# A change to a kernel

A Trainium2 kernel in raw Bass. Each change is traced through the code before it is run; then its result is given, and at the end why.

## The inputs

From the reference program:

~~~python
kernel_name = 'mk_hybrid_d2_jaxref_r4_56f1ab'
~~~

The reference program's inputs, by name, type and shape:

~~~text
L0_attn_a_x: float32 [1, 4096, 256]
L0_attn_a_W_qkv: float32 [768, 256]
L0_attn_a_W_o: float32 [256, 256]
L0_attn_b_W_Q: float32 [256, 256]
L0_attn_b_W_K: float32 [256, 256]
L0_attn_b_W_V: float32 [256, 256]
L0_attn_b_W_O: float32 [256, 256]
L0_ffn_W_exp: float32 [256, 1024]
L0_ffn_b_exp: float32 [1024]
L0_ffn_up_weights: float32 [10, 512, 2, 2]
L0_ffn_up_bias: float32 [1024]
L0_ffn_down_weights: float32 [10, 512, 2, 2]
L0_ffn_W_con: float32 [1024, 256]
L0_ffn_b_con: float32 [256]
L0_ffn_down_bias: float32 [256]
L1_attn_a_Wq: float32 [256, 1024]
L1_attn_a_Wk: float32 [256, 1024]
L1_attn_a_Wv: float32 [256, 1024]
L1_attn_a_Wo: float32 [1024, 256]
L1_attn_a_bo: float32 [256]
L1_attn_b_Wq: float32 [256, 256]
L1_attn_b_bq: float32 [256]
L1_attn_b_Wdown: float32 [256, 64]
L1_attn_b_bdown: float32 [64]
L1_attn_b_Wup: float32 [64, 512]
L1_attn_b_bup: float32 [512]
L1_attn_b_Wout: float32 [256, 256]
L1_attn_b_bout: float32 [256]
L1_ffn_w_gate: int32 [768, 256]
L1_ffn_w_up: int32 [768, 256]
L1_ffn_w_down: int32 [256, 768]
~~~

## The kernel

This version passes the check below. Parts that the changes do not touch are left out, as marked.

~~~python
from contextlib import ExitStack
import concourse.bass as bass
from concourse import mybir
F32 = mybir.dt.float32
BF16 = mybir.dt.bfloat16
I32 = mybir.dt.int32
ACT = mybir.ActivationFunctionType
ALU = mybir.AluOpType
AX = mybir.AxisListType
P = 128
BANK = 512
S = 4096
D = 256
DK = D // P
# ... lines 15 to 17 left out
CHUNK = 512
TPC = CHUNK // P
CHUNKS = S // CHUNK
# ... lines 21 to 25 left out
DMA = 16
class Head:
    def __init__(self, turn, r):
        self.turn, self.r = turn, r
    def at(self, per_head, c):
        return self.turn * (3 * per_head) + (self.r * per_head + c)
    def past(self, per_head, c):
        return self.at(per_head, c + 1)
# ... lines 34 to 49 left out
def begin_at_one(sp, *semaphores):
    for s in semaphores:
        sp.sem_inc(s, 1)
# ... lines 53 to 65 left out
def attention(nc, sem, tag, q_parts, k_parts, v_cols_dram, heads_out, consts, beside=None):
# ... lines 67 to 71 left out
    work = [sum(job[2] for job in jobs[:j + 1]) for j in range(len(jobs))]
# ... lines 73 to 76 left out
    with ExitStack() as ctx:
        def sb(name, shape, dt):
            return ctx.enter_context(nc.sbuf_tensor(f"{tag}_{name}", shape, dt))
        def ps(name, shape):
            return ctx.enter_context(nc.psum_tensor(f"{tag}_{name}", shape, F32))
# ... lines 82 to 101 left out
        exp_ready = sem(f"{tag}_exp_ready")
# ... lines 103 to 284 left out
        self.turn, self.r = turn, parity
    def at(self, per_chunk, c):
        return self.turn * (2 * per_chunk) + (self.r * per_chunk + c)
    def past(self, per_chunk, c):
        return self.at(per_chunk, c + 1)
# ... lines 290 to 299 left out
def each_chunk(eng, ahead, work, before=None, ready=nothing):
    def step(n):
        if before:
            before(n.next())
        work(n, lambda: ahead(n.next()))
    if before:
        before(Chunk(0, 0))
    ahead(Chunk(0, 0))
    ready()
    with eng.Fori(0, CHUNKS // 2 - 1) as turn:
        for r in range(2):
            step(Chunk(turn, r))
    step(Chunk(CHUNKS // 2 - 1, 0))
    work(Chunk(CHUNKS // 2 - 1, 1), nothing)
def two_ahead(eng, load, work, load_once=nothing):
# ... lines 315 to 322 left out
class Stage:
    def __init__(self, nc, sem, ctx, tag):
        self.nc, self.ctx, self.tag, self.new_sem = nc, ctx, tag, sem
    def sb(self, name, shape, dt=F32):
        return self.ctx.enter_context(self.nc.sbuf_tensor(f"{self.tag}_{name}", shape, dt))
    def ps(self, name, shape):
        return self.ctx.enter_context(self.nc.psum_tensor(f"{self.tag}_{name}", shape, F32))
    def sem(self, name):
        return self.new_sem(f"{self.tag}_{name}")
def by_chunk(x):
    return x.rearrange("(n t p) d -> n p t d", t=TPC, p=P)
class Normed:
    def __init__(self, st, x, ident):
        self.st, self.nc, self.x, self.ident = st, st.nc, by_chunk(x), ident
        self.raw = st.sb("raw", [P, 2, TPC, D])
        self.normed = st.sb("normed", [P, TPC, D])
# ... lines 339 to 343 left out
        self.xt = st.sb("xt", [P, 2, DK, CHUNK])
        self.turned_ps = st.ps("turned_ps", [P, DK, CHUNK])
# ... lines 346 to 351 left out
        self.normed_ready = st.sem("normed_ready")
        self.turned_ready = st.sem("turned_ready")
        self.xt_ready = st.sem("xt_ready")
        self.from_one = (self.normed_ready, self.turned_ready, self.xt_ready)
# ... lines 356 to 360 left out
    def power(self, pool, n):
        pool.wait_ge(self.variance_ready, n.at(1, 1))
        pool.tensor_tensor(self.inverse[:, :], self.variance[:, :], self.power_of[:, :],
                           ALU.pow).then_inc(self.inverse_ready, 1)
# ... lines 365 to 386 left out
    def turn(self, pe, n):
        pe.wait_ge(self.normed_ready, n.past(TPC, TPC))
        pe.wait_ge(self.xt_ready, n.past(DK, 0))
        for k in range(DK):
            for t in range(TPC):
                done = pe.transpose(self.turned_ps[:, k, t * P:(t + 1) * P], self.normed[:, t, k * P:(k + 1) * P],
                                    self.ident[:, :])
            done.then_inc(self.turned_ready, 1)
    def copy(self, act, n):
        for k in range(DK):
            act.wait_ge(self.turned_ready, n.past(DK, k + 1))
            self.nc.scalar.copy(self.xt[:, n.parity, k, :], self.turned_ps[:, k, :]).then_inc(self.xt_ready, 1)
def turn_weights(nc, sem, tag, ident, matrices):
    pieces = []
    for src, dst, factor in matrices:
        rows, cols = src.shape
# ... lines 403 to 406 left out
    with ExitStack() as ctx:
        st = Stage(nc, sem, ctx, tag)
        N = 4
        raw = [st.sb(f"raw{i}", [P, D]) for i in range(N)]
        raw_int = [st.sb(f"raw_int{i}", [P, D], I32) for i in range(N)]
        turned = st.sb("turned", [P, N, DK, P])
        turned_ps = st.ps("turned_ps", [P, N, BANK])
        piece_loaded = [st.sem(f"piece_loaded{i}") for i in range(N)]
        dequantised, turned_ready, copied = st.sem("dequantised"), st.sem("turned_ready"), st.sem("copied")
# ... lines 416 to 462 left out
def project(nc, sem, tag, x, ident, q_parts, k_parts, v_cols_dram, weights, rotary=None):
    with ExitStack() as ctx:
        st = Stage(nc, sem, ctx, tag)
        front = Normed(st, x, ident)
        wq, wk, wv = (st.sb(n, [P, DK, D]) for n in ("wq", "wk", "wv"))
# ... lines 468 to 479 left out
        v_ps = st.ps("v_ps", [P, 2, BANK])
        w_loaded, w_made = st.sem("w_loaded"), st.sem("w_made")
# ... lines 482 to 484 left out
        v_ready, v_read = st.sem("v_ready"), st.sem("v_read")
# ... lines 486 to 507 left out
            def work(n, load_later):
                sp.wait_ge(front.normed_ready, n.past(TPC, TPC))
                load_later(table=False)
                sp.wait_ge(v_read, n.at(2, 4))
                sp.dma_start(v_cols_dram.rearrange("h p (n t) c -> n p h (t c)", t=TPC)[n.index],
                             v_tiles[:, :, :, :].rearrange("p h t c -> p h (t c)")).then_inc(v_stored, DMA)
                for u, (kind, m) in enumerate(UNITS):
                    b = u % 2
                    sp.wait_ge(cut_done[b], n.past(2, u // 2 + 1))
                    sp.sem_inc(passed[2], 1)
                    dst = (q_parts, k_parts)[kind].rearrange("a (m p) (n s) -> n m p a s", p=P, s=CHUNK)[n.index][m]
                    sp.dma_start(dst, parts[:, b]).then_inc(parts_stored[b], DMA)
                if partner_w:
                    sp.wait_ge(pair_read, n.at(4, 6))
                    load_later(values=False)
# ... lines 523 to 553 left out
            def work(n, ahead_next):
                ahead_next()
                cut(pool, n, 1)
            each_chunk(pool, lambda n: front.power(pool, n), work)
        @block.tensor
        def _(pe):
            def weights_ready():
                pe.wait_ge(w_loaded, W_LOADS)
                if W_MADE:
                    pe.wait_ge(w_made, W_MADE)
            def work(n, ahead_next):
                xt = front.xt[:, n.parity]
                pe.wait_ge(front.xt_ready, n.past(DK, DK))
                for i in range(2):
                    pe.wait_ge(v_read, n.at(2, i + 1))
                    for j in range(2):
                        t = 2 * i + j
                        for k in range(DK):
                            done = pe.matmul(v_ps[:, i, j * D:(j + 1) * D], xt[:, k, t * P:(t + 1) * P], wv[:, k, :],
                                             start=k == 0, stop=k == DK - 1)
                    done.then_inc(v_ready, 1)
                for u in range(4):
                    if u == 3:
                        ahead_next()
                    pair(n, u, xt)
# ... lines 579 to 589 left out
        def _(act):
            act.wait_ge(v_tiles_set, 2)
            act.sem_inc(pair_read, 2)
            act.sem_inc(v_read, 2)
            def work(n, ahead_next):
                act.wait_ge(v_stored, n.past(DMA, 0))
                for i in range(2):
                    act.wait_ge(v_ready, n.at(2, i + 1))
                    nc.scalar.copy(v_tiles[:, :, 2 * i:2 * i + 2, 0:HD].rearrange("p h t c -> p t h c"),
                                   v_ps[:, i, :].rearrange("p (t h c) -> p t h c", t=2, h=H)).then_inc(v_read, 1)
                if not partner_w:
                    for u in range(4):
                        b = u % 2
                        if u == 3:
                            ahead_next()
                        act.wait_ge(pair_ready, n.at(4, u + 1))
                        act.wait_ge(cut_done[b], n.past(2, u // 2))
                        nc.scalar.copy(value[:, b], pair_ps[:, b, 0, :]).then_inc(pair_read, 1)
                else:
                    ahead_next()
            each_chunk(act, lambda n: front.copy(act, n), work)
        @block.vector
        def _(dve):
            def make_partners():
                dve.wait_ge(w_loaded, W_LOADS)
# ... lines 615 to 617 left out
            def work(n, ahead_next):
                for u, (kind, m) in enumerate(UNITS):
                    b = u % 2
                    if partner_w:
                        dve.wait_ge(pair_ready, n.at(4, u + 1))
                        dve.wait_ge(cut_done[b], n.past(2, u // 2))
                        if u == 0:
                            dve.wait_ge(table_loaded[n.parity], n.turn * 2 * DMA + (n.r // 2 + 1) * 2 * DMA)
                        for i, rot in enumerate((rot_a, rot_b)):
                            table = cos_sin[:, n.parity, i, :]
                            done = nc.vector.tensor_tensor(rot[:, b], pair_ps[:, b, i, :], table, ALU.mult)
                        done.then_inc(pair_read, 1)
                    if u == 2:
                        ahead_next()
                    if u != 1:
                        cut(dve, n, u)
            dve.wait_ge(v_tiles_set, 2)
            each_chunk(dve, lambda n: front.finish_normalise(dve, n), work, before=lambda n: front.find_moments(dve, n),
                       ready=make_partners if partner_w else nothing)
def merge_heads(nc, sem, tag, x, x_out, heads_out, w_out):
    with ExitStack() as ctx:
        st = Stage(nc, sem, ctx, tag)
# ... lines 640 to 642 left out
        rows = st.sb("rows", [P, 2, DK, CHUNK])
# ... lines 644 to 648 left out
        y_ps = st.ps("y_ps", [P, 2, BANK])
        w_loaded, spread_set = st.sem("w_loaded"), st.sem("spread_set")
# ... lines 651 to 658 left out
        def _(sp):
            begin_at_one(sp, scaled_ready, spread_ready, y_added, *y_stored)
            def load_weights():
                sp.dma_start(w[:, :, :], w_out.rearrange("(k p) n -> p k n", p=P)).then_inc(w_loaded, DMA)
            def load(n, attended=True, residual=True):
                full = loaded[n.parity]
                if attended:
                    cut = heads_out.rearrange("h r (n s) -> n h r s", s=CHUNK)[n.index]
                    for m in range(DK):
                        sp.dma_start(rows[:, n.parity, m, :], cut[m * H // 2:(m + 1) * H // 2, 0:HD, :]).then_inc(full, DMA)
# ... lines 669 to 671 left out
            def work(n, load_later):
                sp.wait_ge(scaled_ready, n.past(DK, DK))
                load_later(residual=False)
                sp.wait_ge(y_added, n.past(2, 2))
                sp.dma_start(by_chunk(x_out)[n.index], y[:, n.parity]).then_inc(y_stored[n.parity], DMA)
                load_later(attended=False)
            two_ahead(sp, load, work, load_weights)
            for b in range(2):
                sp.wait_ge(y_stored[b], 1 + CHUNKS // 2 * DMA)
# ... lines 681 to 692 left out
        def _(pe):
# ... lines 694 to 700 left out
            def work(n, ahead_next):
                pe.wait_ge(scaled_ready, n.past(DK, DK))
                pe.wait_ge(y_added, n.past(2, 0))
                for i in range(2):
                    if i == 1:
                        ahead_next()
                    for j in range(2):
                        t = 2 * i + j
                        for m in range(DK):
                            done = pe.matmul(y_ps[:, i, j * D:(j + 1) * D], scaled[:, n.parity, m, t * P:(t + 1) * P],
                                             w[:, m, :], start=m == 0, stop=m == DK - 1)
                    done.then_inc(y_ready, 1)
            each_chunk(pe, ahead, work, ready=lambda: pe.wait_ge(w_loaded, DMA))
        @block.vector
        def _(dve):
# ... lines 716 to 723 left out
            def work(n, ahead_next):
                ahead_next()
                dve.wait_ge(y_stored[n.parity], 1 + n.turn * DMA + n.r // 2 * DMA)
                dve.wait_ge(x_loaded[n.parity], n.turn * DMA + (n.r // 2 + 1) * DMA)
                for i in range(2):
                    dve.wait_ge(y_ready, n.at(2, i + 1))
                    nc.vector.tensor_tensor(y[:, n.parity, 2 * i:2 * i + 2, :].rearrange("p t d -> p (t d)"), y_ps[:, i, :],
                                            raw[:, n.parity, 2 * i:2 * i + 2, :].rearrange("p t d -> p (t d)"),
                                            ALU.add).then_inc(y_added, 1)
            each_chunk(dve, ahead, work)
def feed_forward(nc, sem, tag, x, x_out, ident, hidden, w_in, w_gate, w_down, in_bias=None, out_biases=()):
    M = hidden // P
    gated = w_gate is not None
    with ExitStack() as ctx:
        st = Stage(nc, sem, ctx, tag)
        front = Normed(st, x, ident)
# ... lines 740 to 749 left out
        y_ps = st.ps("y_ps", [P, 2, BANK])
        w_loaded, bias_added = st.sem("w_loaded"), st.sem("bias_added")
# ... lines 752 to 767 left out
        def _(sp):
            begin_at_one(sp, y_added, *y_stored, *front.from_one)
            def load_weights():
                with nc.allow_non_contiguous_dma(reason="1024 bias values by partition"):
                    for dst, src in loads:
                        sp.dma_start(dst, src).then_inc(w_loaded, DMA)
            def work(n, load_later):
                sp.wait_ge(y_added, n.past(2, 2))
                sp.dma_start(by_chunk(x_out)[n.index], y[:, n.parity]).then_inc(y_stored[n.parity], DMA)
                load_later()
            two_ahead(sp, lambda n: front.load(sp, n), work, load_weights)
            for b in range(2):
                sp.wait_ge(y_stored[b], 1 + CHUNKS // 2 * DMA)
        @block.gpsimd
        def _(pool):
            front.start_power(pool)
            def add_biases():
                pool.wait_ge(w_loaded, W_LOADS)
                pool.tensor_tensor(bias_out[:, 0, :], bias_out[:, 0, :], bias_out[:, 1, :], ALU.add).then_inc(bias_added, 1)
                pool.wait_ge(bias_added, 1)
            def work(n, ahead_next):
                ahead_next()
                if out_biases:
                    pool.wait_ge(front.normed_ready, n.past(TPC, TPC))
                    flat_x = front.raw[:, n.parity].rearrange("p (i t) d -> p i (t d)", i=2)
                    for i in range(2):
                        pool.tensor_tensor(flat_x[:, i, :], flat_x[:, i, :], bias_out[:, 0, :], ALU.add).then_inc(biased, 1)
                        pool.wait_ge(biased, n.at(2, i + 1))
            each_chunk(pool, lambda n: front.power(pool, n), work, ready=add_biases if out_biases else nothing)
        @block.tensor
        def _(pe):
            def work(n, ahead_next):
                xt = front.xt[:, n.parity]
                pe.wait_ge(front.xt_ready, n.past(DK, DK))
                for m in range(M):
                    pe.wait_ge(act_ready, n.at(M, m + 1))
                    for g, w in enumerate((wg, wi) if gated else (wi,)):
                        for k in range(DK):
                            done = pe.matmul(up_ps[:, m % 2, g, :], w[:, k, m * P:(m + 1) * P], xt[:, k, :],
                                             start=k == 0, stop=k == DK - 1)
                    done.then_inc(up_ready, 1)
                ahead_next()
                pe.wait_ge(y_added, n.past(2, 0))
                for i in range(2):
                    for j in range(2):
                        t = 2 * i + j
                        for m in range(M):
                            if i == 0 and j == 0:
                                pe.wait_ge(act_ready, n.at(M, m + 3))
                            done = pe.matmul(y_ps[:, i, j * D:(j + 1) * D], act_t[:, m, t * P:(t + 1) * P], wd[:, m, :],
                                             start=m == 0, stop=m == M - 1)
                    done.then_inc(y_ready, 1)
            each_chunk(pe, lambda n: front.turn(pe, n), work, ready=lambda: pe.wait_ge(w_loaded, W_LOADS))
        @block.scalar
        def _(act):
            act.sem_inc(act_ready, 2)
            def work(n, ahead_next):
                for m in range(M):
                    act.wait_ge(up_ready, n.at(M, m + 1))
                    if gated:
                        act.wait_ge(act_ready, n.at(M, m + 1))
                        nc.scalar.activation(silu_t[:, m % 2, :], up_ps[:, m % 2, 0, :], ACT.Silu).then_inc(silu_ready, 1)
                    else:
                        nc.scalar.activation(act_t[:, m, :], up_ps[:, m % 2, 0, :], ACT.Gelu,
                                             bias=bias_in[:, m:m + 1]).then_inc(act_ready, 1)
                ahead_next()
            each_chunk(act, lambda n: front.copy(act, n), work, ready=lambda: act.wait_ge(w_loaded, W_LOADS))
        @block.vector
        def _(dve):
            def work(n, ahead_next):
                for m in range(M if gated else 0):
                    if m == M - 2:
                        ahead_next()
                    dve.wait_ge(silu_ready, n.at(M, m + 1))
                    nc.vector.tensor_tensor(act_t[:, m, :], up_ps[:, m % 2, 1, :], silu_t[:, m % 2, :],
                                            ALU.mult).then_inc(act_ready, 1)
                if not gated:
                    ahead_next()
                if out_biases:
                    dve.wait_ge(biased, n.at(2, 2))
                dve.wait_ge(y_stored[n.parity], 1 + n.turn * DMA + n.r // 2 * DMA)
                for i in range(2):
                    dve.wait_ge(y_ready, n.at(2, i + 1))
                    nc.vector.tensor_tensor(y[:, n.parity, 2 * i:2 * i + 2, :].rearrange("p t d -> p (t d)"), y_ps[:, i, :],
                                            front.raw[:, n.parity, 2 * i:2 * i + 2, :].rearrange("p t d -> p (t d)"),
                                            ALU.add).then_inc(y_added, 1)
            each_chunk(dve, lambda n: front.normalise(dve, n), work)
# ... lines 855 to 861 stand in the diff
        st = Stage(nc, sem, ctx, tag)
        front = Normed(st, x, ident)
# ... lines 864 to 888 stand in the diff
            def work(n, load_later):
# ... lines 890 to 908 stand in the diff
                xt = front.xt[:, n.parity]
                pe.wait_ge(front.xt_ready, n.past(DK, DK))
                for t in range(TPC):
                    if t == 3:
                        ahead_next()
                    for f in range(HALVES):
                        pe.wait_ge(phi_ready, n.at(TPC * HALVES, HALVES * t + f + 1))
                        for k in range(DK):
# ... lines 917 to 991 stand in the diff
        st = Stage(nc, sem, ctx, tag)
        front = Normed(st, x, ident)
# ... lines 994 to 1000 stand in the diff
        bias_all = st.sb("bias_all", [P, 2 * D])
        low = st.sb("low", [P, 2, CHUNK])
        phi = st.sb("phi", [P, 2, PAIRS, CHUNK])
        z, over = st.sb("z", [P, CHUNK]), st.sb("over", [P, CHUNK])
        y = st.sb("y", [P, 2, TPC, D])
        eps = st.sb("eps", [P, 1])
        q_ps = st.ps("q_ps", [P, 2, BANK])
# ... lines 1008 to 1014 stand in the diff
        z_ready, z_copied, over_ready = st.sem("z_ready"), st.sem("z_copied"), st.sem("over_ready")
        spread_ready, divided = st.sem("spread_ready"), st.sem("divided")
        y_ready, y_added, biased = st.sem("y_ready"), st.sem("y_added"), st.sem("biased")
        x_in_y = [st.sem("x_in_y0"), st.sem("x_in_y1")]
        y_stored = [st.sem("y_stored0"), st.sem("y_stored1")]
        state_loaded, wo_loaded = st.sem("state_loaded"), st.sem("wo_loaded")
        W_LOADS = 3 * DMA
        block = ctx.enter_context(nc.Block())
        def each_step(eng, step):
            with eng.Fori(0, CHUNKS // 2 - 1) as turn:
                for r in range(2):
                    step(Chunk(turn, r), True, True)
            step(Chunk(CHUNKS // 2 - 1, 0), True, False)
            step(Chunk(CHUNKS // 2 - 1, 1), False, False)
        @block.sync
        def _(sp):
            begin_at_one(sp, divided, y_added, *front.from_one)
            def load_weights():
                sp.dma_start(state[:, :, :, :], state_in.rearrange("i p a c -> p i a c")).then_inc(state_loaded, DMA)
                sp.dma_start(wo[:, :, :], w_out.rearrange("(k p) n -> p k n", p=P)).then_inc(wo_loaded, DMA)
                sp.dma_start(wq[:, :, :], w_q.rearrange("(k p) n -> p k n", p=P)).then_inc(w_loaded, DMA)
                for i in range(2):
                    sp.dma_start(bias_all[:, i * D:(i + 1) * D], bias.partition_broadcast(P)).then_inc(w_loaded, DMA)
            def load(n, normed=True, residual=True):
                if normed:
# ... lines 1040 to 1042 left out
            def work(n, load_later):
                sp.wait_ge(front.normed_ready, n.past(TPC, TPC))
                load_later(residual=False)
                sp.wait_ge(y_added, n.past(2, 2))
                sp.dma_start(by_chunk(x_out)[n.index], y[:, n.parity]).then_inc(y_stored[n.parity], DMA)
                sp.wait_ge(y_stored[n.parity], n.turn * DMA + (n.r // 2 + 1) * DMA)
                load_later(normed=False)
            two_ahead(sp, load, work, load_weights)
            for b in range(2):
                sp.wait_ge(y_stored[b], CHUNKS // 2 * DMA)
        @block.gpsimd
        def _(pool):
# ... lines 1055 to 1061 left out
            for a in range(PAIRS):
                for half in range(2):
                    cut = spread[:, a, half * EL:(half + 1) * EL]
                    pool.affine_select(out=cut, in_=cut, compare_op=ALU.not_equal, fill=1.0,
                                       base=-(a % 4 * QUADRANT + a // 4 * 2 + half), pattern=[[0, EL]],
                                       channel_multiplier=1).then_inc(constants_set, 1)
            pool.wait_ge(constants_set, 3 + 2 * PAIRS)
            def step(n, _, two_more):
                pool.wait_ge(x_in_y[n.parity], n.turn * DMA + (n.r // 2 + 1) * DMA)
                for i in range(2):
                    flat = y[:, n.parity, 2 * i:2 * i + 2, :].rearrange("p t d -> p (t d)")
                    pool.tensor_tensor(flat, flat, bias_all[:, :], ALU.add).then_inc(biased, 1)
                    pool.wait_ge(biased, n.at(2, i + 1))
                if two_more:
                    front.power(pool, n.next().next())
            for r in range(2):
                front.power(pool, Chunk(0, r))
            pool.wait_ge(w_loaded, W_LOADS)
            each_step(pool, step)
        @block.tensor
        def _(pe):
            def query(n, a):
                pe.wait_ge(phi_ready, n.at(PAIRS, a + 1))
                for k in range(DK):
                    done = pe.matmul(q_ps[:, a % 2, :], wq[:, k, a * P:(a + 1) * P], front.xt[:, n.parity, k, :],
                                     start=k == 0, stop=k == DK - 1)
                done.then_inc(q_ready, 1)
            def z_of(n, q):
                for p in range(4):
                    a = 4 * q + p
                    pe.wait_ge(phi_ready, n.at(PAIRS, a + 3))
                    done = pe.matmul(z_ps[p * QUADRANT:(p + 1) * QUADRANT, :], z_columns[:, a, :], phi[:, n.parity, a, :],
                                     start=q == 0, stop=q == PAIRS // 4 - 1, tile_position=(0, p * QUADRANT))
                if q == PAIRS // 4 - 1:
                    done.then_inc(z_ready, 1)
            def output(n, i):
                for j in range(2):
                    t = 2 * i + j
                    for a in range(PAIRS):
                        done = pe.matmul(y_ps[:, i, j * D:(j + 1) * D], phi[:, n.parity, a, t * P:(t + 1) * P],
                                         state_wo[:, a, :], start=a == 0, stop=a == PAIRS - 1)
                done.then_inc(y_ready, 1)
            def step(n, more, two_more):
# ... lines 1105 to 1107 left out
                for a in range(PAIRS):
                    pe.wait_ge(divided, n.past(PAIRS, a))
                    pe.matmul(spread_ps[:, :], spread[:, a, :], over[:, :], start=True, stop=True).then_inc(spread_ready, 1)
                    if more:
                        query(n.next(), a)
                        if a == PAIRS // 2 + 1:
                            z_of(n.next(), 0)
                pe.wait_ge(divided, n.past(PAIRS, PAIRS))
                pe.wait_ge(y_added, n.past(2, 0))
                output(n, 0)
                if more:
                    z_of(n.next(), 1)
                if two_more:
# ... lines 1121 to 1136 stand in the diff
            pe.wait_ge(z_columns_set, 4)
            pe.wait_ge(constants_set, 3 + 2 * PAIRS)
            pe.wait_ge(w_loaded, W_LOADS)
            first = Chunk(0, 0)
            front.turn(pe, first)
            pe.wait_ge(front.xt_ready, first.past(DK, DK))
            for a in range(PAIRS):
                query(first, a)
                if a == PAIRS // 2:
                    z_of(first, 0)
            z_of(first, 1)
            front.turn(pe, first.next())
            each_step(pe, step)
        @block.scalar
        def _(act):
            def exponentials(n):
                for a in range(PAIRS):
                    act.wait_ge(low_ready, n.at(PAIRS, a + 1))
                    nc.scalar.activation(low[:, a % 2, :], low[:, a % 2, :], ACT.Exp).then_inc(exp_ready, 1)
                act.wait_ge(z_ready, n.at(1, 1))
                nc.scalar.activation(z[:, :], z_ps[:, :], ACT.Identity, bias=eps[:, 0:1]).then_inc(z_copied, 1)
            def step(n, more, two_more):
                if more:
# ... lines 1160 to 1169 stand in the diff
            front.copy(act, Chunk(0, 1))
            each_step(act, step)
        @block.vector
        def _(dve):
            def low_of(n, a):
                dve.wait_ge(q_ready, n.at(PAIRS, a + 1))
                nc.vector.tensor_scalar(low[:, a % 2, :], q_ps[:, a % 2, :], 0.0, None, ALU.min).then_inc(low_ready, 1)
            def phi_of(n, a):
                dve.wait_ge(exp_ready, n.at(PAIRS, a + 1))
                nc.vector.scalar_tensor_tensor(phi[:, n.parity, a, :], q_ps[:, a % 2, :], 0.0, low[:, a % 2, :],
                                               ALU.max, ALU.add).then_inc(phi_ready, 1)
            def one_over_z(n):
                dve.wait_ge(z_copied, n.at(1, 1))
                nc.vector.reciprocal(over[:, :], z[:, :]).then_inc(over_ready, 1)
            def step(n, more, two_more):
                for a in range(PAIRS):
                    dve.wait_ge(spread_ready, n.at(PAIRS, a + 1))
                    nc.vector.tensor_tensor(phi[:, n.parity, a, :], spread_ps[:, :], phi[:, n.parity, a, :],
# ... lines 1188 to 1192 left out
                if more:
                    phi_of(n.next(), PAIRS - 1)
# ... lines 1195 to 1199 left out
                for i in range(2):
                    dve.wait_ge(y_ready, n.at(2, i + 1))
                    flat = y[:, n.parity, 2 * i:2 * i + 2, :].rearrange("p t d -> p (t d)")
                    nc.vector.tensor_tensor(flat, y_ps[:, i, :], flat, ALU.add).then_inc(y_added, 1)
            dve.sem_inc(phi_ready, 2)
# ... lines 1205 to 1207 left out
            for q in range(2):
                for half in range(2):
                    rows = slice(half * EL, (half + 1) * EL)
                    nc.vector.tensor_copy(z_columns[rows, 4 * q:4 * q + 4, 2 * q + half:2 * q + half + 1],
                                          state[rows, 1, 4 * q:4 * q + 4, half * EL:half * EL + 1]).then_inc(z_columns_set, 1)
            for i in range(2):
                dve.wait_ge(merged, i + 1)
                for j in range(2):
                    nc.vector.tensor_copy(state_wo[:, 4 * i + 2 * j:4 * i + 2 * j + 2, :].rearrange("p a d -> p (a d)"),
                                          y_ps[:, j, :]).then_inc(state_wo_ready, 1)
            for a in range(PAIRS):
# ... lines 1219 to 1223 left out
LATENT = 64
# ... lines 1225 to 1228 left out
        self.turn, self.r = turn, r
    def at(self, c):
        return self.turn * TURN + (self.r + c)
# ... lines 1232 to 1239 left out
def each_tile(eng, steps, ahead, ready=nothing):
    def body(turn, r, present=lambda r: True, more=True):
# ... lines 1242 to 1249 left out
    ready()
# ... lines 1251 to 1257 left out
def attention_over_heads(nc, sem, tag, x, x_out, ident, weights, rotary):
    Wq, bq, Wdown, bdown, Wup, bup, Wout, bout = weights
    with ExitStack() as ctx:
        st = Stage(nc, sem, ctx, tag)
        front = Normed(st, x, ident)
# ... lines 1263 to 1265 left out
        b_rows, ones = st.sb("b_rows", [1, 2, D]), st.sb("ones", [1, P])
# ... lines 1267 to 1282 left out
        v_ps, latent_ps = st.ps("v_ps", [P, D]), st.ps("latent_ps", [LATENT, CHUNK])
        back_ps, y_ps = st.ps("back_ps", [P, DK, P]), st.ps("y_ps", [P, D])
        w_loaded, ones_set = st.sem("w_loaded"), st.sem("ones_set")
        latent_ready, latent_read = st.sem("latent_ready"), st.sem("latent_read")
        qk_ready, v_ready, v_copied = st.sem("qk_ready"), st.sem("v_ready"), st.sem("v_copied")
# ... lines 1288 to 1311 left out
        def _(sp):
            begin_at_one(sp, latent_read, *front.from_one)
            def load_weights():
                for dst, src in loads:
                    sp.dma_start(dst, src).then_inc(w_loaded, DMA)
# ... lines 1317 to 1321 left out
            def work(n, load_later):
                sp.wait_ge(front.normed_ready, n.past(TPC, TPC))
                load_later(residual=False)
                sp.wait_ge(y_added, n.at(TPC, TPC + 2))
                sp.dma_start(by_chunk(x_out)[n.index], y[:, n.parity]).then_inc(y_stored[n.parity], DMA)
                sp.wait_ge(y_stored[n.parity], n.turn * DMA + (n.r // 2 + 1) * DMA)
                load_later(normed=False)
            two_ahead(sp, load, work, load_weights)
            for b in range(2):
                sp.wait_ge(y_stored[b], CHUNKS // 2 * DMA)
        def multiply(eng, i, half):
            heads = (slice(0, SHARE), slice(SHARE, H))[half]
            shape = [P, heads.stop - heads.start, H, HD]
            eng.wait_ge(v_copied, i.at(3))
            eng.wait_ge(back_ready, i.at(1))
            p = probs[:, i.slot, :, heads].rearrange("p h (g o) -> p g h o", o=1).broadcast_to(shape)
            v = v_t[:, i.r % 4, heads, :].rearrange("p g (o d) -> p g o d", o=1).broadcast_to(shape)
            eng.tensor_tensor(out_terms[:, i.r % 4, heads], p, v, ALU.mult).then_inc(out_terms_made[half], 1)
        @block.gpsimd
        def _(pool):
            front.start_power(pool)
            pool.memset(ones[:, :], 1.0).then_inc(ones_set, 1)
            pool.wait_ge(ones_set, 1)
            pool.memset(latent[LATENT:LATENT + 1, :, :], 1.0).then_inc(ones_set, 1)
            pool.wait_ge(ones_set, 2)
            pool.sem_inc(terms_made, 2)
            pool.sem_inc(out_terms_made[1], 2)
# ... lines 1349 to 1361 left out
        def _(pe):
            pe.wait_ge(ones_set, 2)
            pe.sem_inc(back_ready, 4)
# ... lines 1365 to 1371 left out
            def project_tile(i):
# ... lines 1373 to 1382 left out
                pe.wait_ge(v_copied, i.at(2))
                pe.matmul(v_ps[:, :], latent[:, n.parity, tokens], w_up[:, 1, :],
                          start=True, stop=True).then_inc(v_ready, 1)
# ... lines 1386 to 1394 left out
            def project_out(i):
# ... lines 1396 to 1399 left out
                pe.matmul(y_ps[:, :], ones[:, :], b_rows[:, 1, :], start=False, stop=True).then_inc(y_ready, 1)
            each_tile(pe, [(0, project_tile), (4, project_out), (3, turn_back)], [(3, lambda n: front.turn(pe, n))],
                      lambda: pe.wait_ge(w_loaded, W_LOADS))
        @block.scalar
        def _(act):
            act.sem_inc(v_copied, 2)
            act.sem_inc(back_copied, 2)
# ... lines 1407 to 1410 left out
            def copy_v(i):
                if i.r % TPC == 0:
                    copy_latent(i.chunk)
                act.wait_ge(v_ready, i.at(1))
                act.wait_ge(back_ready, i.at(1))
                nc.scalar.copy(v_t[:, i.r % 4, :, :].rearrange("p g d -> p (g d)"), v_ps[:, :]).then_inc(v_copied, 1)
# ... lines 1417 to 1421 left out
            def copy_back(i):
                act.wait_ge(back_ready, i.at(5))
                nc.scalar.copy(attended_t[:, i.slot, :, :], back_ps[:, :, :]).then_inc(back_copied, 1)
            each_tile(act, [(0, copy_v), (1, exponentials), (3, copy_back)], [(3, lambda n: front.copy(act, n))],
                      lambda: act.wait_ge(w_loaded, W_LOADS))
        @block.vector
        def _(dve):
            dve.sem_inc(qk_rotated, 2)
            dve.sem_inc(scores_made, 2)
            dve.sem_inc(probs_made, 2)
            dve.sem_inc(y_added, 2)
            def rotate(i):
# ... lines 1434 to 1450 left out
                nc.vector.tensor_tensor(qk[:, i.slot, :], rot_a[:, :], rot_b[:, :], ALU.add).then_inc(qk_rotated, 1)
            def shift_scores(i):
                dve.wait_ge(terms_made, i.at(3))
                nc.vector.tensor_reduce(scores[:, i.slot, :, :], score_terms[:, i.slot], AX.X, ALU.add).then_inc(scores_made, 1)
# ... lines 1455 to 1460 left out
            def attend(i):
                dve.wait_ge(exp_made, i.at(1))
                nc.vector.tensor_reduce(row_sum[:, :], exps[:, i.slot, :, :], AX.X, ALU.add).then_inc(sum_made, 1)
# ... lines 1464 to 1472 left out
            def add_y(i):
# ... lines 1474 to 1477 left out
                nc.vector.tensor_tensor(y[:, n.parity, t, :], y_ps[:, :], y[:, n.parity, t, :],
                                        ALU.add).then_inc(y_added, 1)
# ... lines 1480 to 1482 left out
BF_STAGES, PAIRS_BF = 10, 512
def fold_butterflies(nc, sem, ctx, w_exp, b_exp, up_weights, up_bias, w_con_turned, down_weights,
                     dma_sems, w_up_out, bias_out, w_down_out):
    W = 2 * PAIRS_BF
    st = Stage(nc, sem, ctx, "fold")
    rows = [st.sb("rows0", [P, DK, W]), st.sb("rows1", [P, DK, W])]
    line = [st.sb("line0", [1, W]), st.sb("line1", [1, W])]
    product, line_product = st.sb("product", [P, DK, PAIRS_BF]), st.sb("line_product", [1, PAIRS_BF])
# ... lines 1491 to 1495 left out
        done = [0]
# ... lines 1497 to 1546 left out
        def sem(name):
            used.append(ctx.enter_context(nc.semaphore(name)))
            return used[-1]
# ... lines 1550 to 1561 left out
def program(nc, ins, out):
    with ExitStack() as ctx:
# ... lines 1564 to 1566 left out
        ident = ctx.enter_context(nc.sbuf_tensor("ident", [P, P], F32))
# ... lines 1568 to 1579 left out
        state = dram("state", [2, P, PAIRS, P])
# ... lines 1581 to 1653 left out
~~~

## The check

Each version is built for the chip and then run in the instruction-level simulator with its race detector on. The run must end, and the outputs must be finite and agree with the reference within bounds. A version can fail by a data race, a semaphore race, a deadlock, NaN or inf, wrong values, a read of memory that it has not written, or a refusal by the build. The simulator fills memory that was never written with NaN and refuses most reads of bytes that still belong to an earlier tile. The race detector takes semaphore waits and drains, with what follows from them, as order. Queue order serves between TensorE's matmuls and transposes, except in the row-tile case below; on another engine it does not order a compute instruction's write after an earlier compute instruction's read, whatever the distance. It also counts as data races, when nothing orders them, two engines on one PSUM bank and 32-partition quadrant, reads included; two matmuls from different row tiles of one tiling mode into one bank and quadrant; and two Pool instructions in which different Q7 cores both read or both write the same 16 partitions, the cores being counted from each operand's start partition. A wait on an engine's compute instruction covers its earlier compute instructions. Most reads of SBUF or PSUM bytes last written under another tensor's name are refused, padding included.

## Change 1, to the kernel above

~~~diff
--- before.py
+++ after.py
@@ -855,7 +855,6 @@
 HL, EL = 16, 64
 WL = HL * EL
 PAIRS = WL // P
-VP = 2 * (EL + 1)
 Z_EPS = 1e-6
 def linear_state(nc, sem, tag, x, ident, w_k, w_v, state_out):
     with ExitStack() as ctx:
@@ -864,25 +863,28 @@
         wk, wv = st.sb("wk", [P, DK, WL]), st.sb("wv", [P, DK, WL])
         low = st.sb("low", [P, 2, BANK])
         phi = st.sb("phi", [P, 2, WL])
-        v_ones = st.sb("v_ones", [P, 2, HL, EL + 1])
-        state = st.sb("state", [P, PAIRS, VP])
+        phi_sum = st.sb("phi_sum", [P, WL])
+        x_kept = st.sb("x_kept", [P, 2, TPC, D])
+        ones = st.sb("ones", [P, P])
+        product = st.sb("product", [P, PAIRS, D])
+        product_t = st.sb("product_t", [P, PAIRS, DK, P])
         wide = st.sb("wide", [P, 2, PAIRS, P])
         k_ps = st.ps("k_ps", [P, 2, BANK])
-        v_ps = st.ps("v_ps", [P, BANK])
-        state_ps = st.ps("state_ps", [P, 3, BANK])
-        w_loaded, ones_set, state_set = st.sem("w_loaded"), st.sem("ones_set"), st.sem("state_set")
-        k_ready, v_ready = st.sem("k_ready"), st.sem("v_ready")
-        low_ready, exp_ready = st.sem("low_ready"), st.sem("exp_ready")
+        product_ps = st.ps("product_ps", [P, 4, 2, D])
+        w_loaded, ones_set = st.sem("w_loaded"), st.sem("ones_set")
+        x_copied = st.sem("x_copied")
+        k_ready, low_ready, exp_ready = st.sem("k_ready"), st.sem("low_ready"), st.sem("exp_ready")
         phi_ready = st.sem("phi_ready")
-        v_copied = st.sem("v_copied")
-        state_ready, state_added = st.sem("state_ready"), st.sem("state_added")
+        phi_added = st.sem("phi_added")
         products = st.sem("products")
+        product_copied, turned, turned_copied = st.sem("product_copied"), st.sem("turned"), st.sem("turned_copied")
+        sum_ready, state_ready = st.sem("sum_ready"), st.sem("state_ready")
         wide_set, stored = st.sem("wide_set"), st.sem("stored")
         HALVES = WL // BANK
         block = ctx.enter_context(nc.Block())
         @block.sync
         def _(sp):
-            begin_at_one(sp, state_added, *front.from_one)
+            begin_at_one(sp, *front.from_one)
             def load_weights():
                 sp.dma_start(wk[:, :, :], w_k.rearrange("(k p) n -> p k n", p=P)).then_inc(w_loaded, DMA)
                 sp.dma_start(wv[:, :, :], w_v.rearrange("(k p) n -> p k n", p=P)).then_inc(w_loaded, DMA)
@@ -890,19 +892,26 @@
                 sp.wait_ge(front.normed_ready, n.past(TPC, TPC))
                 load_later()
             two_ahead(sp, lambda n: front.load(sp, n), work, load_weights)
-            sp.wait_ge(wide_set, 5)
+            sp.wait_ge(wide_set, 1 + 4 * 4)
             sp.dma_start(state_out.rearrange("i p a c -> p i a c"), wide[:, :, :, :]).then_inc(stored, DMA)
             sp.wait_ge(stored, DMA)
         @block.gpsimd
         def _(pool):
             front.start_power(pool)
-            pool.memset(v_ones[:, :, :, EL:EL + 1], 1.0).then_inc(ones_set, 1)
+            pool.memset(ones[:, :], 1.0).then_inc(ones_set, 1)
             pool.wait_ge(ones_set, 1)
-            pool.memset(state[:, :, :], 0.0).then_inc(state_set, 1)
-            pool.wait_ge(state_set, 1)
+            pool.memset(phi_sum[:, :], 0.0).then_inc(phi_added, 2)
+            pool.wait_ge(phi_added, 2)
             pool.memset(wide[:, :, :, :], 0.0).then_inc(wide_set, 1)
             pool.wait_ge(wide_set, 1)
-            each_chunk(pool, lambda n: front.power(pool, n), lambda n, ahead_next: ahead_next())
+            def work(n, ahead_next):
+                for t in range(TPC):
+                    pool.wait_ge(phi_ready, n.at(TPC * HALVES, HALVES * t + HALVES + 2))
+                    pool.tensor_tensor(phi_sum[:, :], phi_sum[:, :], phi[:, t % 2, :], ALU.add).then_inc(phi_added, 1)
+                    pool.wait_ge(phi_added, n.at(TPC, t + 3))
+                    if t == 1:
+                        ahead_next()
+            each_chunk(pool, lambda n: front.power(pool, n), work)
         @block.tensor
         def _(pe):
             def work(n, ahead_next):
@@ -917,75 +926,105 @@
                             done = pe.matmul(k_ps[:, f, :], xt[:, k, t * P:(t + 1) * P], wk[:, k, f * BANK:(f + 1) * BANK],
                                              start=k == 0, stop=k == DK - 1)
                         done.then_inc(k_ready, 1)
-                    for f in range(HALVES):
-                        pe.wait_ge(v_copied, n.at(TPC * HALVES, HALVES * t + f + 1))
-                        for k in range(DK):
-                            done = pe.matmul(v_ps[:, :], xt[:, k, t * P:(t + 1) * P], wv[:, k, f * BANK:(f + 1) * BANK],
-                                             start=k == 0, stop=k == DK - 1)
-                        done.then_inc(v_ready, 1)
-                    if t:
-                        product(n, t - 1)
-                product(n, TPC - 1)
-            def product(n, t):
-                pe.wait_ge(phi_ready, n.at(TPC * HALVES, HALVES * t + HALVES + 2))
-                pe.wait_ge(v_copied, n.at(TPC * HALVES, HALVES * t + HALVES + 1))
-                if t == 0:
-                    pe.wait_ge(state_added, n.past(3, 0))
-                for a in range(PAIRS):
-                    done = pe.matmul(state_ps[:, a // 3, a % 3 * VP:(a % 3 + 1) * VP], phi[:, t % 2, a * P:(a + 1) * P],
-                                     v_ones[:, t % 2, 2 * a:2 * a + 2, :].rearrange("p h c -> p (h c)"),
-                                     start=t == 0 and a % 3 == 0, stop=t == TPC - 1, skip_group_check=True)
-                done.then_inc(products, 1)
-            each_chunk(pe, lambda n: front.turn(pe, n), work, ready=lambda: pe.wait_ge(w_loaded, 2 * DMA))
+                        if t:
+                            multiply(n, t - 1, f)
+                for f in range(HALVES):
+                    multiply(n, TPC - 1, f)
+            def multiply(n, t, f):
+                pe.wait_ge(phi_ready, n.at(TPC * HALVES, HALVES * t + f + 3))
+                pe.wait_ge(x_copied, n.at(1, 2))
+                for a in range(4 * f, 4 * f + 4):
+                    done = pe.matmul(product_ps[:, a // 2, a % 2, :], phi[:, t % 2, a * P:(a + 1) * P],
+                                     x_kept[:, n.parity, t, :], start=False, stop=False, skip_group_check=True)
+                if f == HALVES - 1:
+                    done.then_inc(products, 1)
+            def start_sums():
+                pe.wait_ge(wide_set, 1)
+                pe.wait_ge(ones_set, 1)
+                for b in range(4):
+                    pe.matmul(product_ps[:, b, :, :].rearrange("p a c -> p (a c)"), ones[:, :],
+                              wide[:, 0, 0:4, :].rearrange("p a c -> p (a c)"), start=True, stop=False,
+                              skip_group_check=True)
+                pe.wait_ge(w_loaded, 2 * DMA)
+            each_chunk(pe, lambda n: front.turn(pe, n), work, ready=start_sums)
+            for b in range(4):
+                done = pe.matmul(product_ps[:, b, :, :].rearrange("p a c -> p (a c)"), ones[:, :],
+                                 wide[:, 0, 0:4, :].rearrange("p a c -> p (a c)"), start=False, stop=True,
+                                 skip_group_check=True)
+            done.then_inc(products, 1)
+            pe.wait_ge(phi_added, 2 + CHUNKS * TPC)
+            for a in range(PAIRS):
+                done = pe.matmul(k_ps[:, a // 4, a % 4 * P:(a % 4 + 1) * P], phi_sum[:, a * P:(a + 1) * P], ones[:, :],
+                                 start=True, stop=True)
+            done.then_inc(sum_ready, 1)
+            for a in range(PAIRS):
+                pe.wait_ge(product_copied, a // 2 + 1)
+                if a >= 4:
+                    pe.wait_ge(turned_copied, a // 2 - 1)
+                for k in range(DK):
+                    done = pe.transpose(front.turned_ps[:, a // 2 % 2, (2 * (a % 2) + k) * P:(2 * (a % 2) + k + 1) * P],
+                                        product[:, a, k * P:(k + 1) * P], ident[:, :])
+                if a % 2:
+                    done.then_inc(turned, 1)
+            pe.wait_ge(product_copied, 4)
+            pe.wait_ge(turned_copied, 4)
+            for a in range(PAIRS):
+                for k in range(DK):
+                    done = pe.matmul(product_ps[:, a // 4, :, :].rearrange("p a c -> p (a c)")[:, a % 4 * P:(a % 4 + 1) * P],
+                                     wv[:, k, a * P:(a + 1) * P], product_t[:, a, k, :], start=k == 0, stop=k == DK - 1)
+                if a % 4 == 3:
+                    done.then_inc(state_ready, 1)
         @block.scalar
         def _(act):
-            act.sem_inc(v_copied, 1)
             act.sem_inc(products, 2)
-            act.wait_ge(ones_set, 1)
+            act.sem_inc(x_copied, 1)
+            def copy(n):
+                front.copy(act, n)
+                act.wait_ge(front.normed_ready, n.past(TPC, TPC))
+                act.wait_ge(front.turned_ready, n.past(DK, DK))
+                nc.scalar.copy(x_kept[:, n.parity], front.normed[:, :, :]).then_inc(x_copied, 1)
             def work(n, ahead_next):
                 for t in range(TPC):
                     for f in range(HALVES):
                         act.wait_ge(low_ready, n.at(TPC * HALVES, HALVES * t + f + 1))
                         nc.scalar.activation(low[:, f, :], low[:, f, :], ACT.Exp).then_inc(exp_ready, 1)
-                    act.wait_ge(products, n.at(TPC, t + 1))
-                    for f in range(HALVES):
-                        act.wait_ge(v_ready, n.at(TPC * HALVES, HALVES * t + f + 1))
-                        nc.scalar.copy(v_ones[:, t % 2, f * HL // 2:(f + 1) * HL // 2, 0:EL],
-                                       v_ps[:, :].rearrange("p (h c) -> p h c", c=EL)).then_inc(v_copied, 1)
                 ahead_next()
-            each_chunk(act, lambda n: front.copy(act, n), work)
+            each_chunk(act, copy, work)
+            for b in range(4):
+                act.wait_ge(turned, b + 1)
+                nc.scalar.copy(product_t[:, 2 * b:2 * b + 2, :, :].rearrange("p a k c -> p (a k c)"),
+                               front.turned_ps[:, b % 2, :]).then_inc(turned_copied, 1)
         @block.vector
         def _(dve):
             dve.sem_inc(phi_ready, 2)
-            dve.wait_ge(state_set, 1)
             def work(n, ahead_next):
                 for t in range(TPC):
                     for f in range(HALVES):
-                        j = HALVES * t + f
-                        dve.wait_ge(k_ready, n.at(TPC * HALVES, j + 1))
+                        dve.wait_ge(k_ready, n.at(TPC * HALVES, HALVES * t + f + 1))
                         nc.vector.tensor_scalar(low[:, f, :], k_ps[:, f, :], 0.0, None, ALU.min).then_inc(low_ready, 1)
                     if t == 1:
+                        dve.wait_ge(x_copied, n.at(1, 2))
                         ahead_next()
                     dve.wait_ge(products, n.at(TPC, t + 1))
+                    dve.wait_ge(phi_added, n.at(TPC, t + 1))
                     for f in range(HALVES):
-                        j = HALVES * t + f
-                        dve.wait_ge(exp_ready, n.at(TPC * HALVES, j + 1))
+                        dve.wait_ge(exp_ready, n.at(TPC * HALVES, HALVES * t + f + 1))
                         nc.vector.scalar_tensor_tensor(phi[:, t % 2, f * BANK:(f + 1) * BANK], k_ps[:, f, :], 0.0,
                                                        low[:, f, :], ALU.max, ALU.add).then_inc(phi_ready, 1)
-                dve.wait_ge(products, n.at(TPC, TPC + 2))
-                for i in range(3):
-                    w = min(3, PAIRS - 3 * i)
-                    nc.vector.tensor_tensor(state[:, 3 * i:3 * i + w, :].rearrange("p a c -> p (a c)"),
-                                            state[:, 3 * i:3 * i + w, :].rearrange("p a c -> p (a c)"),
-                                            state_ps[:, i, 0:w * VP], ALU.add).then_inc(state_added, 1)
             each_chunk(dve, lambda n: front.normalise(dve, n), work)
-            dve.wait_ge(state_added, 1 + CHUNKS * 3)
+            dve.wait_ge(products, 3 + CHUNKS * TPC)
+            for b in range(4):
+                nc.vector.tensor_copy(product[:, 2 * b:2 * b + 2, :], product_ps[:, b, :, :]).then_inc(product_copied, 1)
             dve.wait_ge(wide_set, 1)
-            for h in range(2):
-                rows, c0 = slice(h * EL, (h + 1) * EL), h * (EL + 1)
-                nc.vector.tensor_copy(wide[rows, 0, :, h * EL:(h + 1) * EL], state[rows, :, c0:c0 + EL]).then_inc(wide_set, 1)
-                nc.vector.tensor_copy(wide[rows, 1, :, h * EL:(h + 1) * EL],
-                                      state[rows, :, c0 + EL:c0 + EL + 1].broadcast_to([EL, PAIRS, EL])).then_inc(wide_set, 1)
+            for i, ready in ((1, sum_ready), (0, state_ready)):
+                for b in range(2):
+                    dve.wait_ge(ready, b + 1 if i == 0 else 1)
+                    source = product_ps[:, b, :, :].rearrange("p a c -> p (a c)") if i == 0 else k_ps[:, b, :]
+                    for h in range(2):
+                        block_of = slice(h * EL, (h + 1) * EL)
+                        nc.vector.tensor_copy(wide[block_of, i, 4 * b:4 * b + 4, block_of],
+                                              source.rearrange("p (a c) -> p a c", a=4)[block_of, :, block_of]
+                                              ).then_inc(wide_set, 2)
 def linear_output(nc, sem, tag, x, x_out, ident, w_q, state_in, w_out, bias):
     QUADRANT = P // 4
     with ExitStack() as ctx:
@@ -994,7 +1033,6 @@
         wq = st.sb("wq", [P, DK, WL])
         wo = st.sb("wo", [P, PAIRS, D])
         state = st.sb("state", [P, 2, PAIRS, P])
-        state_t = st.sb("state_t", [P, PAIRS, P])
         state_wo = st.sb("state_wo", [P, PAIRS, D])
         z_columns = st.sb("z_columns", [P, PAIRS, QUADRANT])
         spread = st.sb("spread", [P, PAIRS, P])
@@ -1008,7 +1046,6 @@
         spread_ps, z_ps = st.ps("spread_ps", [P, BANK]), st.ps("z_ps", [P, BANK])
         y_ps = st.ps("y_ps", [P, 2, BANK])
         w_loaded, constants_set, z_columns_set = st.sem("w_loaded"), st.sem("constants_set"), st.sem("z_columns_set")
-        state_turned, state_t_ready = st.sem("state_turned"), st.sem("state_t_ready")
         merged, state_wo_ready = st.sem("merged"), st.sem("state_wo_ready")
         q_ready, low_ready, exp_ready = st.sem("q_ready"), st.sem("low_ready"), st.sem("exp_ready")
         phi_ready = st.sem("phi_ready")
@@ -1121,16 +1158,12 @@
                     front.turn(pe, n.next().next())
                 output(n, 1)
             pe.wait_ge(state_loaded, DMA)
-            for a in range(PAIRS):
-                done = pe.transpose(q_ps[:, a // 4, a % 4 * P:(a % 4 + 1) * P], state[:, 0, a, :], ident[:, :])
-            done.then_inc(state_turned, 1)
+            pe.wait_ge(wo_loaded, DMA)
             for i in range(2):
                 if i:
                     pe.wait_ge(state_wo_ready, 2)
-                pe.wait_ge(wo_loaded, DMA)
-                pe.wait_ge(state_t_ready, 2)
                 for a in range(4):
-                    done = pe.matmul(y_ps[:, a // 2, a % 2 * D:(a % 2 + 1) * D], state_t[:, 4 * i + a, :], wo[:, 4 * i + a, :],
+                    done = pe.matmul(y_ps[:, a // 2, a % 2 * D:(a % 2 + 1) * D], state[:, 0, 4 * i + a, :], wo[:, 4 * i + a, :],
                                      start=True, stop=True)
                 done.then_inc(merged, 1)
             pe.wait_ge(state_wo_ready, 4)
@@ -1160,10 +1193,6 @@
                     exponentials(n.next())
                 if two_more:
                     front.copy(act, n.next().next())
-            act.wait_ge(state_turned, 1)
-            for i in range(2):
-                nc.scalar.copy(state_t[:, 4 * i:4 * i + 4, :].rearrange("p a c -> p (a c)"), q_ps[:, i, :]
-                               ).then_inc(state_t_ready, 1)
             act.wait_ge(constants_set, 1)
             front.copy(act, Chunk(0, 0))
             exponentials(Chunk(0, 0))
~~~

### Trace

1. Hunks in order.
 - Constant `VP` goes; `linear_output` later drops its uses of the transposed state.
 - `linear_state` buffers: `v_ones`, `state`, `v_ps`, `state_ps` go. `phi_sum`, `x_kept`, `ones`, `product`, `product_t`, and `product_ps` [P,4,2,256] (4 banks) come.
 - Semaphores: `v_*`, `state_set`, `state_added` go. `x_copied`, `phi_added`, `product_copied`, `turned`, `turned_copied`, `sum_ready` come.
 - SP: `begin_at_one` loses `state_added`; the final wait becomes `1 + 4 * 4`.
 - Pool: new memsets of `ones` and `phi_sum`; `work` now adds `phi` into `phi_sum` and calls `ahead_next()` at `t == 1`.
 - PE: V projection removed, `multiply` by half, `start_sums`, and a tail with sums, transposes and a product with `wv`.
 - Act: `copy` also fills `x_kept`; a tail copies `turned_ps` to `product_t`.
 - DVE: waits on `x_copied` and `phi_added`; a tail fills `product` and `wide`.
 - `linear_output`: `state_t` and its two semaphores go; `merged` matmuls take `state[:, 0, ...]` directly.

2. Space. PSUM: `turned_ps` 2 banks, `k_ps` 2, `product_ps` 4*2*256*4 = 8192 bytes = 4 banks, total 8 of 8. SBUF: additions are 4096 + 8192 + 512 + 8192 + 8192 = 29184 bytes a partition against 8320 + 4160 removed. Growth is about 16 KiB; the named buffers of this stage stay far below the limit.

3. First writers before the loop. `ones`, `phi_sum` and `wide` are memset by Pool, each followed by a Pool wait. `start_sums` waits `wide_set >= 1` and `ones_set >= 1` before reading zeros from `wide`. Its matmul covers a whole bank with `start=True`; the Trainium skill's PSUM page says such a matmul clears the bits over the bank and quadrants, then overwrites and sets the bits it writes. Later `start=False` matmuls therefore add onto zero. That closes the seeding.

4. `x_kept`. Act does `act.sem_inc(x_copied, 1)`, then one increment a chunk. `n.at(1, 2)` is 2 in chunk 0, 5 in chunk 3, 9 in chunk 7: exactly the copy of that chunk. Could the copy for chunk n+1 overwrite chunk n-1's slot while PE reads it? Act waits `turned_ready` for n+1, which PE raises at `t == 3` of chunk n, after every `multiply` of n-1. A wait on an engine's compute instruction covers its earlier compute instructions, so this closes.

5. `phi` and its readers. DVE starts `phi_ready` at 2, then adds one per half. For t=0, f=0 `multiply` waits for 3, for t=1, f=1 it waits for 2+1+3 = 6; both match the written half. DVE rewrites slot 0 at t=2 after `products >= 3` (2 initial plus t=0) and `phi_added >= 3` (2 from the memset plus t=0). Both readers of the slot have finished. No data race appears here.

6. Pool's `work`, chunk 0, by hand. Through `each_chunk`, `power(0)` runs first, and `ahead_next` of chunk 0 is `power(1)`.
 - t=0: `pool.wait_ge(phi_ready, n.at(TPC * HALVES, HALVES * t + HALVES + 2))` is 0 + 2 + 2 = 4, both halves of t=0. The add raises `phi_added` to 3, and `n.at(TPC, 3)` = 3 is met.
 - t=1: the wait is 2 + 2 + 2 = 6, both halves of t=1. Only after the add does `if t == 1: ahead_next()` issue `power(1)`.

7. Question: can DVE write `phi` for t=1 before `power(1)`? In DVE's `work` the order at t=1 is: two `low` instructions, then `dve.wait_ge(x_copied, n.at(1, 2))` and `ahead_next()`, then the waits on `products` and `phi_added`, and only then the two `scalar_tensor_tensor` writes of `phi`. `ahead_next()` is `front.normalise(dve, Chunk 1)`.

8. What `normalise` waits for. Its body is left out. The printed `power` waits `variance_ready` at `n.at(1, 1)`, computes `self.inverse` from `self.variance`, and raises `inverse_ready`. `inverse` is the per-token factor that the normalised rows need, and `project` splits the work into `find_moments` and `finish_normalise` around that Pool step. `normed` for chunk 1 cannot be formed on DVE without chunk 1's `inverse`, so a wait on `inverse_ready` for chunk 1 has to lie within that call. No other user of `inverse_ready` is printed.

9. The cycle at chunk 0.
 - DVE is inside `normalise(1)` and wants `inverse_ready` from Pool's `power(1)`. `phi_ready` stands at 2 + 2 = 4.
 - Pool is at t=1, wanting `phi_ready >= 6`, with `power(1)` behind that wait in the same instruction stream.
 - DVE's increments to 5 and 6 stand after `normalise(1)` in its own stream.
 Each engine waits for an instruction behind the other's wait. Does another engine supply either count? `phi_ready` is raised only by DVE; `inverse_ready` only by the printed Pool `power`. Nothing breaks the cycle. The old line `lambda n, ahead_next: ahead_next()` had Pool issue `power` with no dependence on `phi`.

10. Other engines at that point. PE completes `k` for t=1: half 0 needs 3 and half 1 needs 4, both met; `multiply` for t=0 also runs. Act finishes both exponentials of t=1. PE at t=2 then wants `phi_ready >= 5` and stops. `x_copied >= 2` was met from the initial `copy(Chunk(0, 0))`, so DVE does reach `normalise(1)`. The stall does not depend on timing.

11. Anything earlier than the stall? Pool's in-place `phi_sum` add follows a Pool wait on its memset. PE's `product_ps` writes meet no other reader in chunk 0. Act's initial increment of `products` precedes DVE's first wait, and PE's first increment follows through `phi_ready`. None of these fails before the stall.

12. Tails, briefly. The final `products` count is 2 + 32 + 1 = 35 and DVE waits 3 + 32 = 35. `phi_added` ends at 2 + 32 = 34, as PE waits. `wide_set` ends at 1 + 8*2 = 17, as SP waits. `turned_copied` before a=4 is awaited at 1, at a=6 at 2, matching the two-bank ring. In `linear_output`, state arrives under `state_loaded`, awaited by PE. `merged` contracts over the partitions of `state`: the new product has `wv` as stationary operand, so the state lies transposed and the transpose may go. These close.

13. Weighing. The counts of the tails and the slot reuse of `phi` and `x_kept` close. The fault met first, on every schedule, is Pool's `power(1)` placed behind `phi` of t=1 while DVE needs it before that `phi`. The only unseen link is the wait inside `normalise`, which the data flow demands. The forecast is a hang in the first chunk of `linear_state`.

Verdict before the run: it deadlocks (chance of passing: 4 in 100).

### Result

The version deadlocked.

~~~text
DeadlockException: Deadlock detected!
simulate(): machine quiescent with 15 timeline(s) still parked — deadlock:
  Core 0: DVE waits for PL, PL waits for DVE.
  The program has branches, so an instruction said to be still to come may never run.
  Core 0: DVE is stuck at I-33474 (FusedRegOps, just before kernel.py:385): s2_inverse_ready (Sem124) is 2 and must be >= 3. PL I-26999 (TensorTensor, kernel.py:363) would add 1, but comes 3 instructions after I-26990, where PL is stuck; 2 more instructions would add to it.
  Core 0: PL is stuck at I-26990 (TensorTensor, kernel.py:910): s2_phi_ready (Sem159) is 4 and must be >= 6. DVE I-27742 (TensorScalarPtr, kernel.py:1012) adds 1 on each pass of its loop, and DVE is stuck in that loop at I-33474; 31 more instructions would add to it.
  Core 0: PE is stuck at I-27144 (Matmult, kernel.py:926): s2_phi_ready (Sem159) is 4 and must be >= 5. DVE I-27742 (TensorScalarPtr, kernel.py:1012) adds 1 on each pass of its loop, and DVE is stuck in that loop at I-33474; 31 more instructions would add to it.
  Core 0: SP is stuck at I-33460 (FusedRegO
~~~

## Trying a fix

Step 9 found it: DVE's s2_inverse_ready wait at 2 of 3 is its wait inside normalise(1), and PL's s2_phi_ready wait at 4 of 6 blocks power(1). PE at 4 of 5 only follows. Pool must issue power(1) before waiting for phi of t=1.

~~~diff
--- before.py
+++ after.py
@@ -910,5 +910,5 @@
                     pool.tensor_tensor(phi_sum[:, :], phi_sum[:, :], phi[:, t % 2, :], ALU.add).then_inc(phi_added, 1)
                     pool.wait_ge(phi_added, n.at(TPC, t + 3))
-                    if t == 1:
+                    if t == 0:
                         ahead_next()
             each_chunk(pool, lambda n: front.power(pool, n), work)
~~~

After the add of t=0, Pool waits only for the next chunk's variance. DVE reaches that in normalise with phi of t=0 already counted, and PE's k for t=1 needs phi_ready at most 4 in chunk 0, so the cycle opens. No count or space total moves. The risk is a fault in the tails or in linear_output, which have not run; their printed counts and bank uses agree, so success is likely. Chance of passing: 86 in 100.

The patched version passed the check.

The run confirms that `if t == 0:` cures the cycle and that the tails pass the check; the patched version was not run on a chip. Nothing of the change is given up. "Pool waits only for the next chunk's variance" omits `pool.wait_ge(phi_added, n.at(TPC, t + 3))`, which its own add has met. The wait "inside normalise(1)" rests on left-out lines. Calling `ahead_next()` first, as `feed_forward` does, would also put `power(1)` before the wait for `phi` of t=1, but that was not run.

## Why change 1 failed

An engine runs its stream in order, so an increment that stands behind a wait arrives only after that wait is met. Before the change, Pool's work in this stage was only `lambda n, ahead_next: ahead_next()`, with no wait on `phi`, so `power` could always follow the variance.

A chip would hang too: the Trainium skill's hang page lists an unsatisfiable set of semaphore waits as a cause.

The trace in hindsight. The forecast was reached by the real cause; steps 7 to 9 decided it, comparing where each engine places `ahead_next()`. One clause of step 9 is too strong: `inverse_ready` is not raised only by the printed `power`, since the message finds 2 where `power` for chunk 0 alone adds 1. The other count comes from left-out lines and does not break the cycle. Recounted: Pool's wait of 6, PE's of 5 at t=2, `products` 2 + 32 + 1 = 35, `phi_added` 34, `wide_set` 1 + 16 = 17, and SBUF additions 29184 bytes all hold. Step 8 inferred the wait on `inverse_ready` from the left-out body of `normalise`; the message shows DVE parked on that semaphore. The tails of step 12 were not reached in the failing run, but the patched version contains them unchanged and passed.

To carry over. When a wait on another engine's results comes to stand before a step such as `power`, check whether that engine needs the step's output, directly or through other engines, before it produces the awaited result. Here that meant comparing the position of the two `ahead_next()` calls trip by trip.
